# A change to a kernel

A Trainium2 kernel in raw Bass. Each change is traced through the code before it is run; then its result is given, and at the end why.

## The inputs

From the reference program:

~~~python
kernel_name = 'mk_adaln_attn_ffn_d1_seqx_r8_74b6df'
~~~

The reference program's inputs, by name, type and shape:

~~~text
x: float32 [8, 128, 512]
itok_B_14_62: int32 [8]
itok_B_3_7: int32 [8]
L0_cond_W: float32 [512, 512]
L0_cond_b: float32 [512]
L0_cond_lora_A: float32 [64, 512, 16]
L0_cond_lora_B: float32 [64, 512, 16]
L0_attn_Wq: float32 [512, 512]
L0_attn_Wkv: float32 [512, 256]
L0_attn_Wo: float32 [512, 512]
L0_attn_bo: float32 [512]
L0_cond2_A: float32 [8, 512, 16]
L0_cond2_B: float32 [8, 16, 512]
L0_ffn_A: float32 [64, 16, 512]
L0_ffn_B: float32 [64, 512, 16]
L0_ffn_Wr: float32 [64, 512]
~~~

## The kernel

This version passes the check below. Parts that the changes do not touch are left out, as marked.

~~~python
from contextlib import ExitStack
import concourse.bass as bass
from concourse import mybir
F32 = mybir.dt.float32
F32R = mybir.dt.float32r
BF16 = mybir.dt.bfloat16
I32 = mybir.dt.int32
ALU = mybir.AluOpType
ACT = mybir.ActivationFunctionType
AX_X = mybir.AxisListType.X
P = 128
def adaln_attn_ffn_kernel(nc, x, cond_ids, cond2_ids, W, b, lora_A, lora_B, Wq, Wkv, Wo, bo,
                          cond2_A, cond2_B, ffn_A, ffn_B, Wr, out):
    NBATCH, T, D = x.shape
    NPAIR = NBATCH // 2
    R = lora_A.shape[2]
    NLORA, NCOND2 = lora_A.shape[0], cond2_A.shape[0]
    KV = Wkv.shape[1]
    H, G, HD = 32, 8, 16
    REP = H // G
    C = D // P
    K, RF, _ = ffn_A.shape
    NI = K * RF // P
    NH = K * RF
    TOP8 = 2
    SCALE = float(HD) ** -0.5
    LORA_SCALE, FFN_SCALE = 2.0, 2.0
    FAR = -3.0e38
    assert T == P and NBATCH * R == P and G * HD == P and C == REP == 4 and 2 * K == P
    with ExitStack() as ctx:
        def sb(name, shape, dt=F32):
            return ctx.enter_context(nc.sbuf_tensor(name, shape, dt))
        def sem(name):
            return ctx.enter_context(nc.semaphore(name))
        def sems(name):
            return [sem(f"{name}{s}") for s in range(2)]
        ident = sb("ident", [P, P])
        identb = sb("identb", [P, P], BF16)
        causal = sb("causal", [P, 4, P], BF16)
        own = sb("own", [P, NBATCH])
        ownz = sb("ownz", [P, NBATCH])
        own2 = sb("own2", [P, NBATCH])
        maxsel = sb("maxsel", [P, G])
        onespad = sb("onespad", [P, 2, 32])
        fold_parts = sb("fold_parts", [P, 2 * C * (2 * D + KV)], F32R)
        w_parts = fold_parts[:, 0:2 * C * D].rearrange("p (a c n) -> p a c n", a=2, c=C)
        wq_parts = fold_parts[:, 2 * C * D:4 * C * D].rearrange("p (a c n) -> p a c n", a=2, c=C)
        wkv_parts = fold_parts[:, 4 * C * D:].rearrange("p (a c n) -> p a c n", a=2, c=C)
        hGT = fold_parts[:, 0:4 * NH].rearrange("p (a i s t) -> p a i s t", a=2, i=NI, s=2)
        q_parts = fold_parts[:, 0:4 * REP * P].rearrange("p (a s n) -> p a s n", a=2, s=2)
        k_parts = [fold_parts[:, a * G * P:(a + 1) * G * P].rearrange("p (g t) -> p g t", g=G) for a in range(2)]
        xT = [sb("xT", [P, 2, C, 2, P], F32R),
              fold_parts[:, 4 * REP * P:4 * REP * P + 4 * C * P].rearrange("p (a c s t) -> p a c s t", a=2, c=C, s=2)]
        fb_low = fold_parts[:, 4 * NH:4 * NH + NI * D].rearrange("p (i n) -> p i n", i=NI)
        wo_low = fold_parts[:, 4 * NH + NI * D:].rearrange("p (r n) -> p r n", r=REP)
        fb_high = sb("fb_high", [P, NI, D], F32R)
        wo_high = sb("wo_high", [P, REP, D], F32R)
        fb_parts, wo_parts = (fb_high, fb_low), (wo_high, wo_low)
        wf_flat = sb("wf_flat", [P, 2 * (C + 1) * (D + KV)], F32R)
        wf = wf_flat[:, :].rearrange("p (a c n) -> p a c n", a=2, c=C + 1)
        QKN = G // 2 * REP * P
        QX_flat, KX_flat = wf_flat[:, 0:2 * QKN], wf_flat[:, 2 * QKN:2 * QKN + 2 * G * P]
        QX = [QX_flat[:, s * QKN:(s + 1) * QKN].rearrange("p (j n) -> p j n", j=G // 2) for s in range(2)]
        KX = [KX_flat[:, s * G * P:(s + 1) * G * P].rearrange("p (j t) -> p j t", j=G) for s in range(2)]
        ranks_flat = sb("ranks_flat", [P, 3 * 2 * C * P], F32R)
        QUARTER = NBATCH // 2 * R
        adapters = ranks_flat[:, 0:4 * C * P].rearrange("p (a c n) -> p a c n", a=2, c=C)
        la_parts = adapters[:, :, :, QUARTER:3 * QUARTER]
        lb_parts = ranks_flat[:, 4 * C * P:].rearrange("p (a c n) -> p a c n", a=2, c=C)
        mm_parts = ranks_flat[:, 0:2 * (NH + K)].rearrange("p (a n) -> p a n", a=2)
        uT = sb("uT", [P, 2, 2, P], F32R)
        wob_parts = sb("wob_parts", [P, 2, REP, P], F32R)
        b_parts = sb("b_parts", [P, 2, C], F32R)
        big = sb("big", [P, D * RF])
        w_sb = big[:, 0:C * D].rearrange("p (c n) -> p c n", c=C)
        wq_sb = big[:, C * D:2 * C * D].rearrange("p (c n) -> p c n", c=C)
        wkv_sb = big[:, 2 * C * D:2 * C * D + C * KV].rearrange("p (c n) -> p c n", c=C)
        fb_raw = big[:, :]
        faT = big[:, 0:C * (NH + K)].rearrange("p (c n) -> p c n", c=C)
        woT = big[:, C * (NH + K):C * (NH + K) + C * D].rearrange("p (c r n) -> p c r n", c=C, r=REP)
        PT = [big[:, s * G * 4 * P:(s + 1) * G * 4 * P].rearrange("p (g n) -> p g n", g=G) for s in range(2)]
        fa_flat = sb("fa_flat", [P, NI * D])
        fa_sb = fa_flat[:, :].rearrange("p (i n) -> p i n", i=NI)
        hG = [fa_flat[:, n * NH:(n + 1) * NH] for n in range(2)]
        c32, z32 = [[fa_flat[:, at + s * n:at + (s + 1) * n] for s in range(2)]
                    for at, n in ((2 * NH, REP * P), (2 * NH + 2 * REP * P, P))]
        ROUTER = 2 * NH + 2 * (REP + 1) * P
        rs, rest, ex, gate = [[fa_flat[:, at + s * K:at + (s + 1) * K] for s in range(2)]
                              for at in range(ROUTER, ROUTER + 8 * K, 2 * K)]
        gate2 = [sb(f"gate2_{s}", [P, 2 * K]) for s in range(2)]
        wo_sb = sb("wo_sb", [P, REP, D])
        b_sb = sb("b_sb", [P, C])
        bo_sb = sb("bo_sb", [P, C])
        ids = sb("ids", [1, 2, NBATCH], I32)
        ca_sb = sb("ca_sb", [P, C, NBATCH * R])
        cb_sb = sb("cb_sb", [P, D])
        brow = sb("brow", [P, D + KV])
        bq = sb("bq", [P, REP])
        bkv_bc = brow[:, D:D + KV]
        bo_bc = brow[:, 0:D]
        cbT = sb("cbT", [P, C, P])
        bz = sb("bz", [P, 1])
        xs = [sb(f"xs{s}", [P, D]) for s in range(2)]
        xr_flat = sb("xr_flat", [P, 2 * D])
        xr = [xr_flat[:, s * D:(s + 1) * D] for s in range(2)]
        la_sb, lb_sb = [t.rearrange("p (c n) -> p c n", c=C) for t in xr]
        wr_sb = cb_sb[0:K, :]
        kn = xr_flat[:, :].rearrange("p (g j d) -> p g j d", g=G, j=G)
        vn = sb("vn", [P, G, G, HD])
        zx = sb("zx", [P, NBATCH, P])
        vpad = [sb(f"vpad{s}", [P, G, 32]) for s in range(2)]
        q_dram = nc.dram_tensor("q_dram", [2, NBATCH, P, REP * P], F32, kind="Internal").ap()
        k_dram = nc.dram_tensor("k_dram", [2, G, P, P], F32, kind="Internal").ap()
        mx = [sb(f"mx{s}", [P, REP, G]) for s in range(2)]
        mhl = [sb(f"mhl{s}", [P, REP, G, 2], BF16) for s in range(2)]
        rden, ctxT, zT, fin = cb_sb, xT[0], uT, xs
        gateT = cb_sb[:, 0:2 * P]
        top = [sb(f"top{s}", [P, 8 * TOP8]) for s in range(2)]
        nmax = [sb(f"nmax{s}", [P, 1]) for s in range(2)]
        gsum = [sb(f"gsum{s}", [P, 2]) for s in range(2)]
        X = [ctx.enter_context(nc.psum_tensor(f"X{s}", [P, 1024], F32)) for s in range(2)]
        CX = [ctx.enter_context(nc.psum_tensor(f"CX{s}", [P, 512], F32)) for s in range(2)]
        DN = [ctx.enter_context(nc.psum_tensor(f"DN{s}", [P, 512], F32)) for s in range(2)]
        PV = [CX[0][:, :], X[0][:, 0:512]]
        bank = [X[0][:, 0:512], X[0][:, 512:1024], X[1][:, 0:512], X[1][:, 512:1024],
                CX[0][:, :], CX[1][:, :], DN[0][:, :], DN[1][:, :]]
        NB = len(bank)
        consts = sem("consts")
        pool_step = sem("pool_step")
        zeroed = sem("zeroed")
        maxsel_ready, kx_zeroed = sem("maxsel_ready"), sem("kx_zeroed")
        dve_passed, pool_passed = sem("dve_passed"), sem("pool_passed")
        ids_in = sem("ids_in")
        w_in = [sem(f"w_in{c}") for c in range(C)]
        w_high, w_low = sem("w_high"), sem("w_low")
        ranks_high, ranks_low = sem("ranks_high"), sem("ranks_low")
        bias_in, bo_in = sem("bias_in"), sem("bo_in")
        la_in, lb_in, lb_pool_in = sem("la_in"), sem("lb_in"), sem("lb_pool_in")
        ca_in, cb_in = sem("ca_in"), sem("cb_in")
        wo_in = sem("wo_in")
        fa_in = sem("fa_in")
        fb_in = sem("fb_in")
        wr_in = sem("wr_in")
        fb_step = sem("fb_step")
        fb_ready = sem("fb_ready")
        pre_high = sem("pre_high")
        pre_ps = sem("pre_ps")
        pre_out = [sem("pre_dve"), sem("pre_act")]
        x_in = sems("x_in")
        xr_in = sems("xr_in")
        xT_ps, xT_high, xT_ready = sem("xT_ps"), sem("xT_high"), sem("xT_ready")
        u_ps, u_high, u_ready = sem("u_ps"), sem("u_high"), sem("u_ready")
        kv_ps, kv_ready, zx_ready = sem("kv_ps"), sem("kv_ready"), sem("zx_ready")
        kT_ps, khigh_ready, klow_ready, k_stored = sem("kT_ps"), sem("khigh_ready"), sem("klow_ready"), sem("k_stored")
        q_ps, qhigh_ready, qlow_ready, q_stored = sem("q_ps"), sem("qhigh_ready"), sem("qlow_ready"), sem("q_stored")
        qk_in, vpad_ready = sem("qk_in"), sems("vpad_ready")
        s_ps, max_ready, mhi_ready, m_ready = sems("s_ps"), sems("max_ready"), sems("mhi_ready"), sems("m_ready")
        mT_ps, mT_ready = sems("mT_ps"), sems("mT_ready")
        st_ps, exp_ready, pm_ready = sems("st_ps"), sems("exp_ready"), sems("pm_ready")
        den_ps, pv_ps, rden_ready, c_ready, c_high, ctx_ready = (
            sems("den_ps"), sems("pv_ps"), sems("rden_ready"), sems("c_ready"), sems("c_high"), sems("ctx_ready"))
        z_ps, z_sum, z_high, z_ready = sems("z_ps"), sems("z_sum"), sems("z_high"), sems("z_ready")
        r_ps, h_ps = sems("r_ps"), sems("h_ps")
        topk, gexp = sems("topk"), sems("gexp")
        dstep, CHAIN = sems("dstep"), 9
        gT_ps, gT_ready, hG_ready, hGT_high, hGT_ready = sem("gT_ps"), sem("gT_ready"), sems("hG_ready"), sems("hGT_high"), sems("hGT_ready")
        o_ps, xb_ready, fin_ready, stored = sems("o_ps"), sems("xb_ready"), sems("fin_ready"), sems("stored")
        jobs = [("fold", n, part) for n in range(C + 1) for part in ("q", "kv")]
        jobs += [("bias_row", 0, "q"), ("bias_row", 0, "kv"), ("cbT", 0, ""), ("bias_col", 0, ""), ("bz", 0, "")]
        NFIRST = len(jobs)
        jobs += [("woT", r, "") for r in range(REP)] + [("faT", i, "") for i in range(NI)] + [("wrT", 0, "")]
        NLAST = len(jobs)
        jobs += [("wob", 0, "")] + [("mm", n, "") for n in range(3)]
        NSCORES = len(jobs) - 1
        at = {job: j for j, job in enumerate(jobs)}
        SPLIT = ("fold", "cbT", "wob", "mm")
        by_act = [job[0] not in SPLIT and j % 2 == 1 for j, job in enumerate(jobs)]
        def finished(n):
            return n - sum(by_act[:n]), sum(by_act[:n])
        def wait_jobs(eng, n):
            eng.wait_ge(pre_out[0], finished(n)[0])
            if finished(n)[1]:
                eng.wait_ge(pre_out[1], finished(n)[1])
        def bank_number(j):
            if j < 2 * (C + 1):
                return j % NB
            if j < NFIRST:
                return (j + 2) % NB
            if j < NLAST:
                return (2, 3, 4, 5, 6, 7, 3, 5, 7, 2, 4, 0, 1)[j - NFIRST]
            return 4 + (j - NLAST) % 2
        def job_bank(j):
            return bank[bank_number(j)]
        def wait_bank(eng, j):
            k = max(k for k in range(j) if bank_number(k) == bank_number(j))
            eng.wait_ge(pre_out[by_act[k]], finished(k + 1)[by_act[k]])
        def job_io(job):
            kind, n, part = job
            o = job_bank(at[job])
            if kind == "fold" and part == "q":
                return (o.rearrange("p (g r d) -> p r g d", g=G, r=REP),
                        [wf[:, a, n, 0:D].rearrange("p (r g d) -> p r g d", r=REP, g=G) for a in range(2)])
            if kind == "fold":
                return (o[:, 0:KV].rearrange("p (g t d) -> p t g d", g=G, t=2),
                        [wf[:, a, n, D:D + KV].rearrange("p (t g d) -> p t g d", t=2, g=G) for a in range(2)])
            if kind == "bias_row" and part == "q":
                return (o.rearrange("p (g r d) -> p r g d", g=G, r=REP),
                        brow[:, 0:D].rearrange("p (r g d) -> p r g d", r=REP, g=G))
            if kind == "bias_row":
                return (o[:, 0:KV].rearrange("p (g t d) -> p t g d", g=G, t=2),
                        bkv_bc.rearrange("p (t g d) -> p t g d", t=2, g=G))
            if kind == "bias_col":
                return o[:, 0:REP], bq[:, :]
            if kind == "cbT":
                return (o.rearrange("p (c q n) -> p c q n", c=C, q=2),
                        [adapters[:, a].rearrange("p c (q n) -> p c q n", q=4)[:, :, 0::3, :] for a in range(2)])
            if kind == "woT":
                return o.rearrange("p (c n) -> p c n", c=C), woT[:, :, n, :]
            if kind == "faT":
                return o.rearrange("p (c n) -> p c n", c=C), faT[:, :, n * P:(n + 1) * P]
            if kind == "wrT":
                return o[:, 0:C * K].rearrange("p (c n) -> p c n", c=C), faT[:, :, NH:NH + K]
            if kind == "wob":
                return o.rearrange("p (r n) -> p r n", r=REP), [wob_parts[:, a] for a in range(2)]
            if kind == "bz":
                return o[:, 0:1], bz[:, :]
            lo, hi = 512 * n, min(512 * n + 512, NH + K)
            return o[:, 0:hi - lo], [mm_parts[:, a, lo:hi] for a in range(2)]
        def place(n):
            return (n + NBATCH // 2) % NBATCH
        def load_wqkv(eng, c):
            eng.dma_start(wq_sb[:, c, :], Wq.rearrange("(p c) n -> p c n", c=C)[:, c]).then_inc(w_in[c], 16)
            eng.dma_start(wkv_sb[:, c, :], Wkv.rearrange("(p c) n -> p c n", c=C)[:, c]).then_inc(w_in[c], 16)
        def load_lora_B(eng, first, end, done):
            with eng.Fori(first, end) as n:
                a = eng.value_load(ids[0:1, 0, bass.ds(n, 1)], min_val=0, max_val=NLORA - 1)
                eng.dma_start(lb_sb[:, :, bass.ds(R * n, R)], lora_B[bass.ds(a, 1)].rearrange(
                    "a (p c) r -> p (a c) r", c=C)).then_inc(done, 16)
        block = ctx.enter_context(nc.Block())
        @block.sync
        def _(sp):
            for c in range(2):
                sp.dma_start(w_sb[:, c, :], W.rearrange("(p c) n -> p c n", c=C)[:, c]).then_inc(w_in[c], 16)
                if c:
                    load_wqkv(sp, c)
            sp.dma_start(ids[:, 0, :], cond_ids.rearrange("(a n) -> a n", a=1)).then_inc(ids_in, 16)
            sp.dma_start(ids[:, 1, :], cond2_ids.rearrange("(a n) -> a n", a=1)).then_inc(ids_in, 16)
            for c in range(2, C):
                sp.dma_start(w_sb[:, c, :], W.rearrange("(p c) n -> p c n", c=C)[:, c]).then_inc(w_in[c], 16)
                load_wqkv(sp, c)
            sp.dma_start(b_sb[:, :], b.rearrange("(p c) -> p c", c=C)).then_inc(bias_in, 16)
            sp.dma_start(bo_sb[:, :], bo.rearrange("(p c) -> p c", c=C)).then_inc(bias_in, 16)
            for s in range(2):
                sp.dma_start(xs[s][:, :], x[s]).then_inc(x_in[s], 16)
            sp.wait_ge(ids_in, 32)
            load_lora_B(sp, 0, NBATCH // 2, lb_in)
            for first in (0, NBATCH // 2):
                with sp.Fori(0, NBATCH // 2) as n:
                    a = sp.value_load(ids[0:1, 0, bass.ds(n + first, 1)], min_val=0, max_val=NLORA - 1)
                    sp.dma_start(la_sb[:, :, bass.ds(R * n + R * place(first), R)], lora_A[bass.ds(a, 1)].rearrange(
                        "a (p c) r -> p (a c) r", c=C)).then_inc(la_in, 16)
            def load_x(i):
                sp.wait_ge(xT_ps, 2 * i)
                for s in range(2):
                    sp.dma_start(xs[s][:, :], x[bass.ds(2 * i + s, 1)].rearrange("a t n -> (a t) n")).then_inc(x_in[s], 16)
            fbv = ffn_B.rearrange("k n r -> k (n r)")
            sp.wait_ge(w_low, C)
            sp.dma_start(fb_raw[0:K, :], fbv).then_inc(fb_in, 16)
            sp.dma_start(fb_raw[K:2 * K, 0:D * RF - 1], fbv[:, 1:D * RF]).then_inc(fb_in, 16)
            load_x(1)
            for g in range(G):
                sp.dma_start(wo_sb[HD * g:HD * (g + 1), :, :],
                             Wo.rearrange("(g r d) n -> g d r n", g=G, r=REP)[g]).then_inc(wo_in, 16)
            sp.wait_ge(pre_ps, at[("cbT", 0, "")] + 1)
            sp.dma_start(wr_sb, Wr).then_inc(wr_in, 16)
            sp.sem_inc(q_stored, 16)
            def load_q(i):
                for a, part in enumerate((0, 0, 1)):
                    sp.dma_start(QX_flat[32 * a:32 * a + 32, :].bitcast(F32).rearrange("x (s j f) -> x s j f", s=2, j=G // 2),
                                 q_dram[part, bass.ds(2 * i, 2)].rearrange("s (j x) f -> x s j f", x=32))\
                      .then_inc(qk_in, 16)
            def load_k(i):
                for a, part in enumerate((0, 1, 0)):
                    for e in range(2):
                        rows = KX_flat[32 * a + HD * e:32 * a + HD * (e + 1), :].bitcast(F32)
                        sp.dma_start(rows.rearrange("d (s l e t) -> d s l e t", s=2, e=2, t=P)[:, :, :, e],
                                     k_dram[part, bass.ds(2 * i, 2)].rearrange("s (l e d) t -> e d s l t", e=2, d=HD)[e])\
                          .then_inc(qk_in, 16)
            def store_q(i):
                sp.wait_ge(qlow_ready, i + 1)
                for a in range(2):
                    sp.dma_start(q_dram[a, bass.ds(2 * i, 2)].rearrange("n p f -> p n f"), q_parts[:, a, :, :].bitcast(F32))\
                      .then_inc(q_stored, 16)
            with sp.Fori(0, NPAIR - 2) as i:
                load_x(i + 2)
                store_q(i)
            for c2 in range(2):
                sp.dma_start(fa_sb[K * c2:K * (c2 + 1), :, :],
                             ffn_A.rearrange("k (i c) n -> c k i n", c=2)[c2]).then_inc(fa_in, 16)
            for i in (NPAIR - 2, NPAIR - 1):
                store_q(i)
            for a, signal in enumerate((khigh_ready, klow_ready)):
                sp.wait_ge(signal, 1)
                sp.dma_start(k_dram[a].rearrange("g p t -> p g t"), k_parts[a].bitcast(F32)).then_inc(k_stored, 16)
            sp.wait_ge(kT_ps, 1)
            sp.wait_ge(q_stored, 32 * NPAIR + 16)
            load_q(0)
            sp.wait_ge(k_stored, 32)
            sp.wait_ge(kx_zeroed, 2)
            load_k(0)
            for s in range(2):
                sp.dma_start(xr[s], x[s]).then_inc(xr_in[s], 16)
            def store(i, s):
                sp.wait_ge(fin_ready[s], i + 1)
                sp.dma_start(out[bass.ds(2 * i + s, 1)].rearrange("a t n -> (a t) n"), fin[s][:, :])\
                  .then_inc(stored[s], 16)
            def load_next(i):
                sp.wait_ge(st_ps[1], 4 * i)
                load_q(i)
                load_k(i)
            load_next(1)
            def store_pair(i):
                for s in range(2):
                    store(i, s)
                    sp.dma_start(xr[s], x[bass.ds(2 * i + 2 + s, 1)].rearrange("a t n -> (a t) n"))\
                      .then_inc(xr_in[s], 16)
# ... lines 327 to 335 left out
        def _(pool):
            steps = [0]
            def then_wait(ins):
                steps[0] += 1
                ins.then_inc(pool_step, 1)
                pool.wait_ge(pool_step, steps[0])
            def band(t, low, high, pattern):
                then_wait(pool.memset(t, 1.0))
                then_wait(pool.affine_select(out=t, in_=t, compare_op=ALU.is_ge, fill=0.0, base=-low,
                                             pattern=[[-a, n] for a, n in pattern], channel_multiplier=1))
                then_wait(pool.affine_select(out=t, in_=t, compare_op=ALU.is_ge, fill=0.0, base=high,
                                             pattern=[[a, n] for a, n in pattern], channel_multiplier=-1))
# ... lines 348 to 356 left out
            for n in (0, NBATCH // 2):
                then_wait(pool.tensor_copy(ownz[:, n:n + NBATCH // 2], own[:, place(n):place(n) + NBATCH // 2]))
            then_wait(pool.tensor_scalar(own2[:, :], own[:, :], LORA_SCALE, None, ALU.mult))
            then_wait(pool.memset(causal[:, :, :], 0.0))
            then_wait(pool.affine_select(out=causal[:, :, :], in_=causal[:, :, :], compare_op=ALU.is_ge,
# ... lines 362 to 386 left out
            def prepare(i):
                for s in range(2):
                    v = vn[:, bass.ds(2 * i + s, 1), :, :].rearrange("p n (l e) d -> p (n l) e d", e=2)
                    o = vpad[s][:, :, :].rearrange("p (l e) d -> p l e d", e=2)
                    pool.tensor_copy(o[:, :, 0, 0:HD], v[:, :, 0, :])
                    pool.tensor_copy(o[:, :, 1, HD:2 * HD], v[:, :, 1, :]).then_inc(vpad_ready[s], 1)
            def masks(i):
                for s in range(2):
                    for u in range(4):
                        pool.wait_ge(exp_ready[s], 4 * i + u + 1)
                        pool.sem_inc(pool_passed, 1)
                        pt = PT[s][:, 2 * u:2 * u + 2, :].rearrange("p g (r q) -> p (g r) q", q=P)
                        pool.affine_select(out=pt, in_=pt, compare_op=ALU.is_ge, fill=0.0, base=0,
                                           pattern=[[0, 2 * REP], [1, P]], channel_multiplier=-1)\
                            .then_inc(pm_ready[s], 1)
            def residual(i):
                for s in range(2):
                    pool.wait_ge(xr_in[s], 16 * i + 16)
                    pool.tensor_tensor(xr[s], xr[s], bo_bc, ALU.add).then_inc(xb_ready[s], 1)
            def context_low(i):
                pool.wait_ge(c_high[0], i + 1)
                pool.tensor_tensor(ctxT[:, 1, :, 0, :], c32[0].rearrange("p (r t) -> p r t", r=REP),
                                   ctxT[:, 0, :, 0, :].bitcast(F32), ALU.subtract).then_inc(ctx_ready[0], 1)
            def hidden_low(i):
                for n in range(2):
                    half = slice(n * NI // 2, (n + 1) * NI // 2)
                    pool.wait_ge(hGT_high[n], i + 1)
                    pool.tensor_tensor(hGT[:, 1, half], hG[n].rearrange("p (i s t) -> p i s t", i=NI // 2, s=2),
                                       hGT[:, 0, half].bitcast(F32), ALU.subtract).then_inc(hGT_ready[n], 1)
# ... lines 416 to 439 left out
        def _(act):
# ... lines 441 to 451 left out
            def act_jobs(first, end):
                for j in range(first, end):
                    src, dst = job_io(jobs[j])
                    if jobs[j][0] in SPLIT:
                        act.wait_ge(pre_ps, j + 1)
                        act.activation(dst[0], src, ACT.Copy).then_inc(pre_high, 1)
                    elif by_act[j]:
                        act.wait_ge(pre_ps, j + 1)
                        act.activation(dst, src, ACT.Copy).then_inc(pre_out[1], 1)
# ... lines 461 to 464 left out
            def x_high(t, h):
                for s in range(2):
                    act.wait_ge(xT_ps, 2 * t + s + 1)
                    act.activation(xT[h][:, 0, :, s, :], X[1][:, s * 512:(s + 1) * 512].rearrange("p (c t) -> p c t", c=C),
                                   ACT.Copy).then_inc(xT_high, 1)
            def q_high(t):
                act.wait_ge(q_ps, t + 1)
                act.wait_ge(q_stored, 32 * t + 16)
                for r in range(REP):
                    act.activation(q_parts[:, 0, :, r * P:(r + 1) * P],
                                   X[0][:, 2 * r * P:2 * (r + 1) * P].rearrange("p (s t) -> p s t", s=2),
                                   ACT.Identity, bias=bq[:, r:r + 1]).then_inc(qhigh_ready, 1)
# ... lines 477 to 491 left out
            act.wait_ge(fb_ready, 1)
            act_jobs(NFIRST, len(jobs))
            def numerators(i):
                for s in range(2):
                    for u in range(4):
                        act.wait_ge(st_ps[s], 4 * i + u + 1)
                        act.activation(PT[s][:, 2 * u:2 * u + 2, :], X[u % 2][:, :].rearrange(
                            "p (g n) -> p g n", g=2), ACT.Exp, scale=SCALE).then_inc(exp_ready[s], 1)
            def context_high(i):
                for s in range(2):
                    act.wait_ge(c_ready[s], i + 1)
                    act.activation(ctxT[:, 0, :, s, :], c32[s].rearrange("p (r t) -> p r t", r=REP), ACT.Copy)\
                       .then_inc(c_high[s], 1)
            def experts(i):
                for s in range(2):
                    act.wait_ge(topk[s], i + 1)
                    act.activation(ex[s], rs[s], ACT.Exp, bias=nmax[s][:, :]).then_inc(gexp[s], 1)
                for n in range(2):
                    act.wait_ge(hG_ready[n], i + 1)
                    act.activation(hGT[:, 0, n * NI // 2:(n + 1) * NI // 2],
                                   hG[n].rearrange("p (i s t) -> p i s t", i=NI // 2, s=2), ACT.Copy)\
                       .then_inc(hGT_high[n], 1)
# ... lines 514 to 518 left out
        def _(dve):
# ... lines 520 to 531 left out
            def dve_jobs(first, end):
                for j in range(first, end):
                    src, dst = job_io(jobs[j])
                    if jobs[j][0] in SPLIT:
                        dve.wait_ge(pre_high, sum(job[0] in SPLIT for job in jobs[:j + 1]))
                        if jobs[j][0] == "cbT":
                            dve.tensor_copy(cbT[:, :, :].rearrange("p c (q n) -> p c q n", q=2), src)
                        dve.tensor_tensor(dst[1], src, dst[0].bitcast(F32), ALU.subtract).then_inc(pre_out[0], 1)
                    elif not by_act[j]:
                        dve.wait_ge(pre_ps, j + 1)
                        dve.tensor_copy(dst, src).then_inc(pre_out[0], 1)
# ... lines 543 to 547 left out
            def x_low(t, h):
                for s in range(2):
                    dve.wait_ge(xT_high, 2 * t + s + 1)
                    dve.tensor_tensor(xT[h][:, 1, :, s, :], X[1][:, s * 512:(s + 1) * 512].rearrange("p (c t) -> p c t", c=C),
                                      xT[h][:, 0, :, s, :].bitcast(F32), ALU.subtract).then_inc(xT_ready, 1)
            def over_x(t, h, more=True):
                dve.wait_ge(u_ps, t + 1)
                for s in range(2):
                    last = dve.tensor_scalar(uT[:, 0, s, :], DN[0][:, s * P:(s + 1) * P],
                                             own2[:, bass.ds(2 * t + s, 1)], None, ALU.mult)
                last.then_inc(u_high, 1)
                dve.wait_ge(u_high, t + 1)
# ... lines 560 to 599 left out
            dve.tensor_tensor(k_parts[1], X[0][:, :].rearrange("p (g t) -> p g t", g=G), k_parts[0].bitcast(F32),
                              ALU.subtract).then_inc(klow_ready, 1)
            dve_jobs(NFIRST + 6, NSCORES)
            def maxima(i, with_jobs=False):
                for u in range(REP):
# ... lines 605 to 608 left out
                for s in range(2):
                    dve.wait_ge(max_ready[s], 4 * i + 4)
                    dve.tensor_scalar(mhl[s][:, :, :, 0], mx[s][:, :, :], -1.0, None, ALU.mult)\
                       .then_inc(mhi_ready[s], 1)
                for s in range(2):
# ... lines 614 to 626 left out
                if with_jobs:
                    dve_jobs(NSCORES, len(jobs))
            def finish(i, s):
                dve.wait_ge(o_ps[s], i + 1)
                dve.wait_ge(xb_ready[s], i + 1)
                dve.tensor_tensor(fin[s][:, :], CX[s][:, :], xr[s], ALU.add).then_inc(fin_ready[s], 1)
            def context_and_gates(i, before=None):
                if before is not None:
                    finish(before, 0)
                for s in range(2):
                    dve.wait_ge(den_ps[s], i + 1)
# ... lines 638 to 642 left out
                def z_sums(s):
                    dve.wait_ge(z_ps[s], i + 1)
                    dve.scalar_tensor_tensor(out=z32[s], in0=DN[s][:, 0:P],
                                             scalar=ownz[:, bass.ds(2 * i + s, 1)],
                                             in1=zx[:, bass.ds(2 * i + s, 1), :].rearrange("p n t -> p (n t)"),
                                             op0=ALU.mult, op1=ALU.add).then_inc(z_sum[s], 1)
                def z_highs(s):
                    dve.wait_ge(z_sum[s], i + 1)
                    dve.tensor_copy(zT[:, 0, s, :], z32[s]).then_inc(z_high[s], 1)
                def z_lows(s):
                    dve.wait_ge(z_high[s], i + 1)
                    dve.tensor_tensor(zT[:, 1, s, :], z32[s], zT[:, 0, s, :].bitcast(F32), ALU.subtract)\
                       .then_inc(z_ready[s], 1)
# ... lines 656 to 664 left out
                def step(n, run):
                    for s in range(2):
                        if n > 1:
                            dve.wait_ge(dstep[s], CHAIN * i + n - 1)
                            dve.sem_inc(dve_passed, 1)
                        run(s).then_inc(dstep[s], 1)
# ... lines 671 to 674 left out
                for s in range(2):
                    dve.wait_ge(dstep[s], CHAIN * i + 2)
                    dve.tensor_scalar(nmax[s][:, :], top[s][:, 0:1], -1.0, None, ALU.mult).then_inc(topk[s], 1)
                step(3, lambda s: dve.match_replace(rest[s], top[s][:, 0:8], rs[s], FAR))
                step(4, lambda s: dve.max(top[s][:, 8:16], rest[s]))
# ... lines 680 to 686 left out
                step(9, lambda s: dve.tensor_scalar(gate2[s].rearrange("p (a k) -> p a k", a=2),
                                                    gate[s].unsqueeze(1).broadcast_to([P, 2, K]), gsum[s][:, 1:2],
                                                    FFN_SCALE, ALU.mult, ALU.mult))
                if before is not None:
                    finish(before, 1)
                dve.wait_ge(gT_ps, i + 1)
                dve.tensor_copy(gateT, DN[0][:, 0:2 * P]).then_inc(gT_ready, 1)
# ... lines 694 to 702 left out
            with dve.Fori(0, NPAIR - 1) as i:
                maxima(i + 1)
                context_and_gates(i + 1, before=i)
            for s in range(2):
                finish(NPAIR - 1, s)
        @block.tensor
        def _(pe):
            def three(o, stationary, moving, start, stop):
                pe.matmul(o, stationary[0], moving[0], start=start, stop=False)
                pe.matmul(o, stationary[0], moving[1], start=False, stop=False)
                return pe.matmul(o, stationary[1], moving[0], start=False, stop=stop)
            def both(view):
                return [view(0), view(1)]
            def turn_x(t):
                for s in range(2):
                    pe.wait_ge(x_in[s], 16 * t + 16)
                    for c in range(C):
                        last = pe.transpose(X[1][:, (s * C + c) * P:(s * C + c + 1) * P], xs[s][:, c::C], ident[:, :])
                    last.then_inc(xT_ps, 1)
# ... lines 722 to 724 left out
                    last = three(DN[0][:, 0:2 * P], both(lambda a: adapters[:, a, c, columns]), both(lambda a: xT[h][:, a, c]),
                                 start=(c == 0), stop=(c == C - 1))
                last.then_inc(u_ps, 1)
                wait_jobs(pe, NFIRST)
                for r in range(REP):
                    o = X[0][:, 2 * r * P:(2 * r + 2) * P]
                    for c in range(C):
                        three(o, both(lambda a: wf[:, a, c, r * P:(r + 1) * P]), both(lambda a: xT[h][:, a, c]),
                              start=(c == 0), stop=False)
                    if r == 0:
                        pe.wait_ge(u_ready, t + 1)
                    last = three(o, both(lambda a: wf[:, a, C, r * P:(r + 1) * P]), both(lambda a: uT[:, a]),
                                 start=False, stop=True)
                last.then_inc(q_ps, 1)
                if more:
                    turn_x(t + 1)
                for s in range(2):
                    for c in range(C):
                        three(CX[s][:, 0:KV], both(lambda a: xT[h][:, a, c, s, :]), both(lambda a: wf[:, a, c, D:D + KV]),
                              start=(c == 0), stop=False)
                    last = three(CX[s][:, 0:KV], both(lambda a: uT[:, a, s, :]), both(lambda a: wf[:, a, C, D:D + KV]),
                                 start=False, stop=True)
                last.then_inc(kv_ps, 1)
            def over_x():
                pe.wait_ge(ranks_low, 2)
                wait_jobs(pe, NFIRST - 2)
                for h in range(2):
                    over_pair(h, h, slice(P, 2 * P))
                for h in range(2):
                    over_pair(NPAIR // 2 + h, h, slice(0, P), more=(h == 0))
                for j in range(NFIRST, NFIRST + 2):
                    run_job(j)
                pe.wait_ge(kv_ready, NPAIR)
                for g in range(G):
                    last = pe.transpose(X[0][:, g * P:(g + 1) * P], kn[:, g, :, :].rearrange("p j d -> p (j d)"), ident[:, :])
                last.then_inc(kT_ps, 1)
                pe.wait_ge(zx_ready, NPAIR)
            def run_job(j):
                kind, n, part = jobs[j]
                o = job_bank(j)
                if NFIRST <= j < NLAST and bank_number(j) < 2:
                    pe.wait_ge(klow_ready, 1)
                else:
                    wait_bank(pe, j)
                if kind in ("fold", "bias_row"):
                    pe.wait_ge(ranks_low, 1)
                    rhs = wq_parts if part == "q" else wkv_parts
                    for c in range(C):
                        lhsT = both(lambda a: lb_parts[:, a, c] if kind == "fold"
                                    else b_parts[:, a, c:c + 1].broadcast_to([P, P]))
                        last = three(o[:, 0:rhs.shape[3]], lhsT, both(lambda a: rhs[:, a, c]),
                                     start=(c == 0), stop=(c == C - 1))
                elif kind == "bias_col":
                    wait_jobs(pe, at[("bias_row", 0, "q")] + 1)
                    for r in range(REP):
                        last = pe.matmul(o[:, r:r + 1], brow[0:1, r * P:(r + 1) * P], ident[0:1, 0:1],
                                         start=True, stop=True)
                elif kind in ("cbT", "woT", "faT", "wrT"):
                    if kind == "cbT":
                        pe.wait_ge(cb_in, 16 * NBATCH)
                    if kind == "woT" and n == 0:
                        pe.wait_ge(wo_in, 16 * G)
                    if kind == "faT" and n == 0:
                        pe.wait_ge(fa_in, 32)
                    if kind == "wrT":
                        pe.wait_ge(wr_in, 16)
                    rows = {"cbT": cb_sb[:, :], "woT": wo_sb[:, n % REP, :], "faT": fa_sb[:, n, :], "wrT": wr_sb}[kind]
                    m = rows.shape[0]
                    for c in range(C):
                        last = pe.transpose(o[:, c * m:(c + 1) * m], rows[:, c::C], ident[0:m, 0:m])
                elif kind == "wob":
                    wait_jobs(pe, at[("woT", REP - 1, "")] + 1)
                    for r in range(REP):
                        for c in range(C):
                            last = pe.matmul(o[:, r * P:(r + 1) * P], woT[:, c, r, :], cbT[:, c, :],
                                             start=(c == 0), stop=(c == C - 1))
                elif kind == "bz":
                    wait_jobs(pe, at[("cbT", 0, "")] + 1)
                    for c in range(C):
                        last = pe.matmul(o[:, 0:1], cbT[:, c, :], bo_sb[:, c:c + 1], start=(c == 0), stop=(c == C - 1))
                else:
                    wait_jobs(pe, at[("wrT", 0, "")] + 1)
                    pe.wait_ge(ca_in, 16 * NBATCH)
                    lo, hi = 512 * n, min(512 * n + 512, NH + K)
                    for c in range(C):
                        last = pe.matmul(o[:, 0:hi - lo], ca_sb[:, c, :], faT[:, c, lo:hi],
                                         start=(c == 0), stop=(c == C - 1))
                last.then_inc(pre_ps, 1)
            for c in range(C):
                for signal, products in ((w_high, ((0, 0),)), (w_low, ((0, 1), (1, 0)))):
                    pe.wait_ge(signal, c + 1)
                    for j in range(2 * C):
                        _, n, part = jobs[j]
                        rhs = wq_parts if part == "q" else wkv_parts
                        for a, b in products:
                            last = pe.matmul(job_bank(j)[:, 0:rhs.shape[3]], w_parts[:, a, c, n::C], rhs[:, b, c],
                                             start=(c == a == b == 0), stop=(c == C - 1 and a == 1))
                        if c == C - 1 and signal is w_low:
                            last.then_inc(pre_ps, 1)
            for j in range(2 * C, NFIRST):
                if jobs[j][0] == "cbT":
                    pe.wait_ge(consts, 1)
                if j == NFIRST - 2:
                    wait_jobs(pe, 4)
                    turn_x(0)
                run_job(j)
            over_x()
            for j in range(NFIRST + 2, NSCORES):
                run_job(j)
            wait_jobs(pe, NLAST)
            pe.wait_ge(maxsel_ready, 2)
            EXPERTS = [(n, 0, b) for n in range(NI) for b in range(2)] + [(n, 1, 0) for n in range(NI)]
            def experts_out(i, s, first, end):
                for m in range(first, end):
                    n, a, b = EXPERTS[m]
                    if n % (NI // 2) == 0 and s == 0 and b == 0:
                        half = n // (NI // 2)
                        pe.wait_ge((hGT_high, hGT_ready)[a][half], i + 1)
                    last = pe.matmul(CX[s][:, :], hGT[:, a, n, s, :], fb_parts[b][:, n, :],
                                     start=False, stop=(m == len(EXPERTS) - 1))
                    if m == len(EXPERTS) - 1:
                        last.then_inc(o_ps[s], 1)
            def scores(i, before=None):
                for u in range(REP):
                    for s in range(2):
                        if u == 0:
                            pe.wait_ge(qk_in, 9 * 16 * (i + 1))
                            if before is not None:
                                pe.wait_ge(hG_ready[s], before + 1)
                        else:
                            pe.wait_ge(max_ready[s], 4 * i + u)
                        for half in range(2):
                            pe.matmul(X[s][:, half * 512:(half + 1) * 512], identb[:, :], causal[:, :, :],
                                      start=True, stop=False)
                            for j in (2 * half, 2 * half + 1):
                                last = pe.matmul(X[s][:, j * 2 * P:(j + 1) * 2 * P], QX[s][0:96, j, u * P:(u + 1) * P],
                                                 KX[s][0:96, 2 * j:2 * j + 2, :], start=False, stop=(j % 2 == 1))
                        last.then_inc(s_ps[s], 1)
                        if before is not None:
                            experts_out(before, 0, 2 * (2 * u + s), 2 * (2 * u + s) + 2)
                    if before is None and u == 1:
                        run_job(NSCORES)
                if before is not None:
                    experts_out(before, 0, 16, 20)
                for s in range(2):
                    pe.wait_ge(m_ready[s], i + 1)
                    for r in range(REP):
                        last = pe.matmul(DN[s][96:96 + 2 * G, r * P:(r + 1) * P], mhl[s][:, r, :, :], identb[:, :],
                                         start=True, stop=True)
                    last.then_inc(mT_ps[s], 1)
                    if before is not None:
                        experts_out(before, 0, 20 + 2 * s, 22 + 2 * s)
            def attention_and_hidden(i, before=None):
                def second_scores(s, u):
                    pe.wait_ge(mT_ready[s], 4 * i + u + 1)
                    if u >= 2:
                        pe.wait_ge(exp_ready[s], 4 * i + u - 1)
                    elif s == 1:
                        pe.wait_ge(exp_ready[0], 4 * i + u + 3)
                    for j in range(2):
                        last = pe.matmul(X[u % 2][:, j * 512:(j + 1) * 512], KX[s][0:112, 2 * u + j, :],
                                         QX[s][0:112, u, :], start=True, stop=True)
                    last.then_inc(st_ps[s], 1)
                def fill(first, end):
                    if before is not None:
                        experts_out(before, 1, first, end)
                def denominators(s, e):
                    pe.wait_ge(pm_ready[s], 4 * i + 4)
                    for l in range(4):
                        last = pe.matmul(DN[s][32 * l:32 * l + 32, :], onespad[:, e, :], PT[s][:, 2 * l + e, :],
                                         start=(e == 0), stop=(e == 1))
                    if e == 1:
                        last.then_inc(den_ps[s], 1)
                def contexts(s):
                    pe.wait_ge(vpad_ready[s], i + 1)
                    if before is not None and s == 0:
                        pe.wait_ge(fin_ready[0], before + 1)
                    for e in range(2):
                        for l in range(4):
                            last = pe.matmul(PV[s][32 * l:32 * l + 32, :], vpad[s][:, 2 * l + e, :], PT[s][:, 2 * l + e, :],
                                             start=(e == 0), stop=(e == 1))
                    last.then_inc(pv_ps[s], 1)
                def z_from_context(s, low):
                    for r in range(REP):
                        for b in range(1 if low else 2):
                            last = pe.matmul(DN[s][:, 0:P], wob_parts[:, b, r], ctxT[:, low, r, s, :],
                                             start=(low == r == b == 0), stop=(low == 1 and r == REP - 1))
                    if low:
                        last.then_inc(z_ps[s], 1)
                def attention_out(s, low):
                    for r in range(REP):
                        for b in range(1 if low else 2):
                            pe.matmul(CX[s][:, :], ctxT[:, low, r, s, :], wo_parts[b][:, r, :],
                                      start=(low == r == b == 0), stop=False)
                def router_scores(s):
                    pe.wait_ge(z_ready[s], i + 1)
                    three(DN[s][:, 256:256 + K], both(lambda a: zT[:, a, s, :]),
                          both(lambda a: mm_parts[:, a, NH:NH + K]), start=True, stop=True).then_inc(r_ps[s], 1)
                second_scores(0, 0)
                second_scores(0, 1)
                fill(0, 4)
                second_scores(0, 2)
                fill(4, 6)
                second_scores(0, 3)
                fill(6, 7)
                second_scores(1, 0)
                fill(7, 10)
                second_scores(1, 1)
                fill(10, 11)
                second_scores(1, 2)
                denominators(0, 0)
                second_scores(1, 3)
                denominators(0, 1)
                contexts(0)
                for e in range(2):
                    denominators(1, e)
                contexts(1)
                if before is None:
                    wait_jobs(pe, len(jobs))
                    pe.wait_ge(fb_ready, 2)
                pe.wait_ge(c_high[0], i + 1)
                z_from_context(0, 0)
                attention_out(0, 0)
                pe.wait_ge(ctx_ready[0], i + 1)
                z_from_context(0, 1)
                attention_out(0, 1)
                pe.wait_ge(c_high[1], i + 1)
                z_from_context(1, 0)
                pe.wait_ge(ctx_ready[1], i + 1)
                z_from_context(1, 1)
                router_scores(0)
                fill(11, 16)
                router_scores(1)
                fill(16, 24)
                for n in range(NI):
                    half, at_n = divmod(n, NI // 2)
                    last = three(X[half][:, at_n * 2 * P:(at_n + 1) * 2 * P], both(lambda a: mm_parts[:, a, n * P:(n + 1) * P]),
                                 both(lambda a: zT[:, a]), start=True, stop=True)
                    if at_n == NI // 2 - 1:
                        last.then_inc(h_ps[half], 1)
                for s in range(2):
                    pe.wait_ge(dstep[s], CHAIN * (i + 1))
                    last = pe.transpose(DN[0][:, s * P:(s + 1) * P], gate2[s][:, :], ident[:, :])
                last.then_inc(gT_ps, 1)
                if before is not None:
                    pe.wait_ge(fin_ready[1], before + 1)
                attention_out(1, 0)
                attention_out(1, 1)
            scores(0)
            attention_and_hidden(0)
            with pe.Fori(0, NPAIR - 1) as i:
                scores(i + 1, before=i)
                attention_and_hidden(i + 1, before=i)
            for s in range(2):
                experts_out(NPAIR - 1, s, 0, len(EXPERTS))
_INS = ['x', 'itok_B_14_62', 'itok_B_3_7', 'L0_cond_W', 'L0_cond_b', 'L0_cond_lora_A', 'L0_cond_lora_B',
        'L0_attn_Wq', 'L0_attn_Wkv', 'L0_attn_Wo', 'L0_attn_bo', 'L0_cond2_A', 'L0_cond2_B',
        'L0_ffn_A', 'L0_ffn_B', 'L0_ffn_Wr']
_OUTS = [((8, 128, 512), 'float32')]
def kernel(**inputs):
    import numpy as _np
    import concourse.bacc as _bacc
    from concourse import mybir as _mybir
    from concourse.bass_utils import run_bass_kernel_spmd as _run
    nc = _bacc.Bacc("TRN2", target_bir_lowering=False, num_devices=1)
    arrays, args = {}, []
    for name in _INS:
        a = _np.ascontiguousarray(inputs[name])
        arrays[f"in_{name}_dram"] = a
        args.append(nc.dram_tensor(f"in_{name}_dram", a.shape, _mybir.dt.from_np(a.dtype), kind="ExternalInput").ap())
    for i, (shape, dtype) in enumerate(_OUTS):
        dt = _mybir.dt.from_np(_np.dtype(dtype))
        args.append(nc.dram_tensor(f"out_{i}_dram", shape, dt, kind="ExternalOutput").ap())
    adaln_attn_ffn_kernel(nc, *args)
    r = _run(nc, [arrays], core_ids=[0])
    return r.results[0]["out_0_dram"]
~~~

## The check

Each version is built for the chip and then run in the instruction-level simulator with its race detector on. The run must end, and the outputs must be finite and agree with the reference within bounds. A version can fail by a data race, a semaphore race, a deadlock, NaN or inf, wrong values, a read of memory that it has not written, or a refusal by the build. The simulator fills memory that was never written with NaN and refuses most reads of bytes that still belong to an earlier tile. The race detector takes semaphore waits and drains, with what follows from them, as order. Queue order serves between TensorE's matmuls and transposes, except in the row-tile case below; on another engine it does not order a compute instruction's write after an earlier compute instruction's read, whatever the distance. It also counts as data races, when nothing orders them, two engines on one PSUM bank and 32-partition quadrant, reads included; two matmuls from different row tiles of one tiling mode into one bank and quadrant; and two Pool instructions in which different Q7 cores both read or both write the same 16 partitions, the cores being counted from each operand's start partition. A wait on an engine's compute instruction covers its earlier compute instructions. Most reads of SBUF or PSUM bytes last written under another tensor's name are refused, padding included.

## Change 1, to the kernel above

~~~diff
--- before.py
+++ after.py
@@ -171,7 +171,7 @@
         jobs += [("woT", r, "") for r in range(REP)] + [("faT", i, "") for i in range(NI)] + [("wrT", 0, "")]
         NLAST = len(jobs)
         jobs += [("wob", 0, "")] + [("mm", n, "") for n in range(3)]
-        NSCORES = len(jobs) - 1
+        NSCORES = len(jobs) - 2
         at = {job: j for j, job in enumerate(jobs)}
         SPLIT = ("fold", "cbT", "wob", "mm")
         by_act = [job[0] not in SPLIT and j % 2 == 1 for j, job in enumerate(jobs)]
@@ -862,8 +862,8 @@
                         last.then_inc(s_ps[s], 1)
                         if before is not None:
                             experts_out(before, 0, 2 * (2 * u + s), 2 * (2 * u + s) + 2)
-                    if before is None and u == 1:
-                        run_job(NSCORES)
+                    if before is None and u < 2:
+                        run_job(NSCORES + u)
                 if before is not None:
                     experts_out(before, 0, 16, 20)
                 for s in range(2):
~~~

### Trace

1. Hunks in order.
 - Hunk 1: `NSCORES = len(jobs) - 2`. It moves the bound in PE's `range(NFIRST + 2, NSCORES)`, in DVE's `dve_jobs(NFIRST + 6, NSCORES)` and in `dve_jobs(NSCORES, len(jobs))` inside `maxima`. Touched: `pre_ps`, `pre_high`, `pre_out[0]`, `mm_parts` and the banks of the mm jobs.
 - Hunk 2: in `scores(0)`, `run_job(NSCORES + u)` for u = 0 and 1, in place of one job at u = 1.

2. Numbering. K = 64, and the `EXPERTS` length 24 used by `fill(16, 24)` gives NI = 8 and NH = 1024. Folds are 0..9, bias_row 10 and 11, cbT 12, bias_col 13, bz 14, so NFIRST = 15. woT is 15..18, faT 19..26, wrT 27, so NLAST = 28; the bank tuple has 13 entries, which agrees. wob is 28, mm0 29, mm1 30, mm2 31. NSCORES goes from 31 to 30. PE now runs job 30 after the u = 0 scores and job 31 after the u = 1 scores, so job order is kept and `pre_ps` still counts in order.

3. Banks: `4 + (j - NLAST) % 2` gives wob 4, mm0 5, mm1 4, mm2 5. Bank 4 is `CX[0]`, bank 5 is `CX[1]`. `scores(0)` itself writes only `X[s]` and `DN[s]`, so the new place collides with no neighbouring score matmul.

4. Can PE deadlock at job 30? `wait_bank(pe, 30)` picks k = 28 and waits for `pre_out[0]` to reach `finished(29)[0]`. DVE does jobs 21..29 in `dve_jobs(NFIRST + 6, NSCORES)` before `maxima(0)`, so job 28 gets there. Job 31 waits on job 29, also before `maxima(0)`. ACT's `act_jobs(NFIRST, len(jobs))` waits `pre_ps` 31 then 32, and PE reaches 32 after u = 1, as in the old order. DVE's u = 0 maxima need only the u = 0 scores. No cycle among the printed waits.

5. Do the operands of job 30 survive until its later issue? It reads `ca_sb` and `faT`, the latter in `big`, where `PT` also lies. ACT writes `PT` in `numerators`, after its own `act.wait_ge(pre_ps, j + 1)` for j = 31, so both mm reads are complete first. That closes the SBUF side. `mm_parts` columns 512:1024 are read by `three(X[half]...)` after `wait_jobs(pe, len(jobs))`; that read is covered too.

6. Does the PSUM of job 30 survive until both readers finish? ACT reads `CX[0]` for the high part before `numerators`, so PE's waits on `exp_ready` cover that read. DVE's low part, `dve.tensor_tensor(dst[1], src, dst[0]..., ALU.subtract)`, reads `CX[0]` too, and for job 30 it now runs in `if with_jobs: dve_jobs(NSCORES, len(jobs))`, the end of `maxima(0)`. Formerly it ran before `maxima(0)`.

7. Who writes `CX[0]` next? `PV = [CX[0][:, :], X[0][:, 0:512]]`, and `contexts(0)` in `attention_and_hidden(0)` writes `PV[0]` on all four 32-partition quadrants. `wait_jobs(pe, len(jobs))` comes only after `contexts(1)`, too late for this write. Job 31 in `CX[1]` is safe: `CX[1]` is first written by `attention_out(1, 0)`, after that wait. Job 30 in `CX[0]` lacks this.

8. Is there another path from DVE's job 30 to `contexts(0)`? PE's waits between: `m_ready` in `scores(0)`, `mT_ready` in `second_scores`, `exp_ready` (ACT), `pm_ready` (Pool), `vpad_ready` (Pool). Printed `numerators` waits on `st_ps` only, and printed `masks` on `exp_ready` only. `wait_bank(pe, 31)` covers DVE job 29, not 30. `fin_ready[0]` is skipped as `before is None`. The lines of `maxima` that presumably raise `m_ready` and `mT_ready` are left out, but they stand before the `with_jobs` call, and a wait on an instruction covers earlier ones only. `context_and_gates(0)` starts on `den_ps`, with `c_ready` waited on by ACT after `numerators`; PE's first wait through it is `c_high[0]`, also after `contexts(0)`.

9. So PE's write to `CX[0]` and DVE's read of it have no order. The Trainium skill's PSUM page says hardware does not arbitrate a TensorE write against a VectorE read on one bank and quadrant, and asks for a semaphore. In simulated time DVE would likely finish long before, as four score groups, exps and masks intervene, so values would probably stay right; the detector goes by order, not time.

10. Weighing: deadlock and SBUF aliasing close; the unordered pair on `CX[0]` (DVE's mm1 low part against `contexts(0)`) holds on every schedule the printed waits allow. The forecast is a data race. The residue of doubt is an unseen wait in the omitted lines.

Verdict before the run: it fails with a data race (chance of passing: 6 in 100).

### Result

The version failed with a data race.

~~~text
PsumBankConflict: PSUM bank conflict (core 0): PE WRITE(CX0) and the earlier DVE READ(CX0) both use PSUM bank 4, partitions 0-31, and nothing orders them: the earlier instruction is DVE instruction #125 and engine PE is only synchronized with DVE instructions through #124.
Prior Instruction I-1161 : DVE TensorTensor wait:S[pre_high]>=14 out=[dt.float32r@ranks_flat_set+1600:[[3072, 128], [1, 512]]] in=[dt.float32@CX0_set:[[512, 128], [1, 512]], dt.float32@ranks_flat_set+512:[[3072, 128], [1, 512]]] op=AluOpType.subtract  update:S[pre_dve]++1
Current Instruction I-2342 :  PE Matmult wait:S[vpad_ready0]>=1 out=[dt.float32@CX0_set:[[512, 32], [1, 512]]] in=[dt.float32@big_set:[[8192, 128], [1, 512]], dt.float32@vpad0_set:[[256, 128], [1, 32]]] start_tensor_calc=True stop_tensor_calc=False tile_size=(128, 32) tile_position=(0, 0) 
~~~

## Trying a fix

Steps 6 to 9 found it: PE I-2342, `contexts(0)` in bank 4 (`CX0`), waits `vpad_ready0`; DVE #125 (I-1161, `pre_high` 14) is mm1's subtract, and PE is covered through #124. Moving `wait_jobs(pe, len(jobs))` before `contexts(0)` orders it, without undoing the new job split.

~~~diff
--- before.py
+++ after.py
@@ -936,4 +936,6 @@
                 second_scores(1, 3)
                 denominators(0, 1)
+                if before is None:
+                    wait_jobs(pe, len(jobs))
                 contexts(0)
                 for e in range(2):
@@ -941,5 +943,4 @@
                 contexts(1)
                 if before is None:
-                    wait_jobs(pe, len(jobs))
                     pe.wait_ge(fb_ready, 2)
                 pe.wait_ge(c_high[0], i + 1)
~~~

The moved wait counts DVE's low parts of mm1 and mm2, so both reads precede PE's write to `CX[0]`. PE has issued both jobs in `scores(0)`, ACT copies them before `numerators`, and DVE's last jobs likely need nothing from `contexts(0)`, so a deadlock is unlikely. Later readers of `mm_parts` still come after the wait. The remaining risk is a left-out wait in `maxima` or a second hidden race. Chance of passing: 92 in 100.

The patched version passed the check.

The run confirms that the moved wait orders `contexts(0)` after DVE's read, on the simulator only, as the patched version was not run on a chip. It also settles the forecast's guess about left-out lines of `maxima`: no deadlock arises. The patch cures the fault and keeps the split. It gives up DVE's mm2 low part overlapping `contexts(0)` to `contexts(1)`; a wait through job 30 there, with the full wait kept after `contexts(1)`, would order the pair too (not run). `CX[1]` needs no mending.

## Why change 1 failed

The deciding rule is that two engines on one PSUM bank and quadrant need an order; it stands in the check and in the Trainium skill's PSUM page. Before the change DVE's read of job 30 preceded `maxima(0)`, so PE's later waits on DVE, likely `max_ready` and `m_ready`, covered it. A chip lacks the order too; whether the two accesses meet there is not shown (not run).

The trace in hindsight. Steps 6 to 8 decided it. Step 8's list of waits passes over `max_ready`, whose counts DVE itself waits for before the `with_jobs` call, so the omission changes nothing. Step 8 rested on left-out lines of `maxima` for `m_ready` and `mT_ready`, marked as presumed; the message settles that no wait covers the read, and with it step 10's doubt about an unseen wait. Step 9's timing remark is a guess that no run shows. The patched version passed with job 30 still in its new place, which bears out the closing of deadlock and SBUF aliasing in steps 4 and 5.

To carry over. When a job is moved later on a consumer engine, recheck which semaphore wait covers its last PSUM access before another engine uses that bank and quadrant: a wait on an instruction that the job used to precede and now follows no longer covers it.
